# A change to a kernel

A Trainium2 kernel in raw Bass. Each change is traced through the code before it is run; then its result is given, and at the end why.

## The inputs

From the reference program:

~~~python
kernel_name = 'mk_decoder_postln_d1_seqx_r8_eb2bc0'
~~~

The reference program's inputs, by name, type and shape:

~~~text
x: float32 [2, 256, 512]
ctx_4096: float32 [2, 512, 512]
L0_attn_w_attn: float32 [512, 1536]
L0_attn_b_attn: float32 [1536]
L0_attn_w_proj: float32 [512, 512]
L0_attn_b_proj: float32 [512]
L0_xattn_Wq: float32 [512, 4096]
L0_xattn_Wk: float32 [512, 1024]
L0_xattn_Wv: float32 [512, 1024]
L0_xattn_Wo: float32 [4096, 512]
L0_xattn_q_norm_w: float32 [128]
L0_xattn_k_norm_w: float32 [128]
L0_ffn_up: float32 [16, 32, 128]
L0_ffn_down: float32 [16, 128, 32]
L0_ffn_perm: int32 [512]
~~~

## The kernel

This version passes the check below. Parts that the changes do not touch are left out, as marked.

~~~python
from contextlib import ExitStack
import concourse.bass as bass
from concourse import mybir
P = 128
ALU = mybir.AluOpType
ACT = mybir.ActivationFunctionType
AX = mybir.AxisListType
F32 = mybir.dt.float32
F32R = mybir.dt.float32r
I32 = mybir.dt.int32
B, S, D = 2, 256, 512
TOK = B * S
TT = TOK // P
KT = D // P
C = 512
CT = C // P
# ... lines 17 to 21 left out
XH, KVH, HD = 32, 8, 128
GRP = XH // KVH
KEYS = C + S
KTL = KEYS // P
HALF = KEYS // 2
X_SCALE = float(HD) ** -0.5
RMS_EPS = 1e-6
FH, FD, FM = 16, 32, 128
HPT = P // FD
def three_passes(nc, out, a_hi, a_lo, b_hi, b_lo, first, last):
    nc.tensor.matmul(out, a_hi, b_hi, start=first, stop=False)
    nc.tensor.matmul(out, a_hi, b_lo, start=False, stop=False)
    return nc.tensor.matmul(out, a_lo, b_hi, start=False, stop=last)
def f32(ap):
    return ap.bitcast(F32)
class Tensors:
    def __init__(self, nc, ctx):
        self.nc, self.ctx = nc, ctx
    def sb(self, name, shape, dt=F32):
        return self.ctx.enter_context(self.nc.sbuf_tensor(name, shape, dt))
    def sem(self, name):
        return self.ctx.enter_context(self.nc.semaphore(name))
HB = SA_HEADS * B
PER_TILE = P // SA_DIM
LT = S // P
# ... lines 47 to 52 stand in the diff
    order = [("S", 0), ("W", 5), ("V", 0), ("E", (0, 0)), ("V", 1), ("E", (0, 1)), ("V", 2), ("E", (0, 2)), ("CT", 0), ("CX", 0), ("V", 3),
             ("E", (0, 3)), ("R", (0, 0)), ("W", 6), ("R", (0, 1))]
    q = 0
    def parts(count):
        nonlocal q
        for _ in range(count):
            n, r = divmod(q, PARTS)
            if r in (1, 3) and n >= 1:
                order.append(("KT", (n - 1, r // 2)))
            if r == 5 and n + 1 < B * CT:
                order.append(("CT", n + 1))
            order.append(("part", (n, r)))
            if r in (1, 3) and n >= 1:
                order.append(("KX", (n - 1, r // 2)))
            if r == 5 and n + 1 < B * CT:
                order.append(("CX", n + 1))
            q += 1
# ... lines 70 to 105 left out
    order += [("Y", 2), ("Y", 3), ("LN", 2)]
    parts(1)
    order += [("X1", 2), ("LN", 3)]
    parts(1)
# ... lines 110 to 119 stand in the diff
    with ExitStack() as ctx:
        t = Tensors(nc, ctx)
        xT_hi, xT_lo = k.x1_hi, k.x1_lo
# ... lines 123 to 131 stand in the diff
        cols = t.sb("cols", [P, NCOLS])
        nw = t.sb("nw", [P, 1])
        even = t.sb("even", [P, 1])
        odd = t.sb("odd", [P, 1])
# ... lines 136 to 144 stand in the diff
        rinv = t.sb("rinv_self", [P, 2, QUAD, 2])
        stats = t.sb("stats1", [P, TT, 6])
# ... lines 147 to 154 stand in the diff
        k_ms = t.sb("k_ms", [P, KVH])
# ... lines 156 to 163 stand in the diff
        w_in = [t.sem(f"w_in{i}") for i in range(KT)]
# ... lines 165 to 168 left out
        qk_ps, q_out, k_out = t.sem("qk_ps"), t.sem("q_out"), t.sem("k_out")
# ... lines 170 to 173 left out
        p_made, rinv_made, norm_made = t.sem("p_made_self"), t.sem("rinv_made_self"), t.sem("norm_made_self")
# ... lines 175 to 181 left out
        ct_ps, ct_hi, ct_lo = t.sem("ct_ps"), t.sem("ct_hi"), t.sem("ct_lo")
# ... lines 183 to 189 stand in the diff
        block = ctx.enter_context(nc.Block())
        ORDER = order_of_work()
        GH = KVH // 2
        RING, GROUPS = (4, 7), (5, 6)
# ... lines 194 to 201 stand in the diff
                continue
            place[what, a] = at, before[at]
            before[at] = what, a
        def bank_of(what, a):
            if what == "part":
                a = (a[0], a[1] - a[1] % 2)
# ... lines 208 to 213 stand in the diff
        def split_of(p, i):
            if p < 7:
                return w_hi[:, SLOT[p], i, :], w_lo[:, SLOT[p], i, :]
            return k.wq_hi[:, i, :], k.wq_lo[:, i, :]
        @block.sync
        def _(sp):
# ... lines 220 to 247 left out
            for n in range(ROWS):
# ... lines 249 to 254 left out
                if n == B * CT + LT:
                    sp.wait_ge(k_store, 16 * n)
# ... lines 257 to 263 stand in the diff
        @block.gpsimd
        def _(pool):
            nc.gpsimd.memset(ident[:], 0.0).then_inc(const, 1)
            nc.gpsimd.iota(rel, [[1, S]], base=-P, channel_multiplier=-1,
# ... lines 268 to 303 left out
            for what, a in ORDER:
# ... lines 305 to 312 left out
                elif what == "part":
                    n, r = a
                    if r in (3, 5) and n < ROWS:
                        g = r // 2 - 1
# ... lines 317 to 322 stand in the diff
                        .then_inc(rstd_made, 1)
        @block.scalar
        def _(act):
            def weights_hi(p, i):
                act.wait_ge(w_in[i], 16 * (p + 1))
                nc.scalar.activation(split_of(p, i)[0], w_raw[:, i, :], ACT.Copy).then_inc(w_his, 1)
# ... lines 329 to 332 left out
            def exponentials(c, i):
                act.wait_ge(s_half, QUAD * c + i + 1)
                act.wait_ge(s_out, QUAD * c + i + 1)
                for qt, (a, e) in enumerate(((0, P), (P, 3 * P))):
                    nc.scalar.activation(s_sb[:, c % 2, i, a:e], s_sb[:, c % 2, i, a:e], ACT.Exp,
                                         bias=nm[:, c % 2, i, qt:qt + 1], scale=-1.0,
                                         accum_out=rsum[:, c % 2, i, qt:qt + 1]).then_inc(p_made, 1)
            def attention_hi(n):
                b, m, _ = QUADS[2 * n]
                act.wait_ge(o_ps, n + 1)
                nc.scalar.activation(xT_hi[:, m, b * S:(b + 1) * S], bank[:, bank_of("PV", n), 0:S], ACT.Identity,
                                     bias=cols[:, 2 * KT + m:2 * KT + m + 1]).then_inc(at_hi, 1)
            def keys_transposed(n, g):
                act.wait_ge(kt_ps, 2 * n + g + 1)
                if n >= 1:
                    act.wait_ge(k_store, 16 * n)
# ... lines 349 to 354 stand in the diff
                    act.wait_ge(g_ps, 4 * n + g + 1)
                    if n >= 1:
                        act.wait_ge(kt_ps, 2 * n + g - 1)
                    nc.scalar.activation(k_rows[:, w, :].rearrange("p h e -> p (h e)"),
                                         bank[:, bank_of("part", (n, 2 * g)), :], ACT.Copy).then_inc(kg_out, 1)
# ... lines 360 to 388 left out
            for what, a in ORDER:
# ... lines 390 to 413 left out
                elif what == "part":
                    part(*a)
                elif what == "XT":
                    act.wait_ge(x1t_ps, a + 1)
# ... lines 418 to 426 stand in the diff
            nc.vector.memset(minus_half[:], -0.5).then_inc(mask, 1)
# ... lines 428 to 431 left out
            nc.vector.tensor_scalar(odd[:], even[:], -1.0, -SA_SCALE, ALU.mult, ALU.add).then_inc(mask, 1)
# ... lines 433 to 438 left out
                nc.vector.tensor_tensor(cT_lo[:, n % 2, :, :], bank[:, bank_of("CT", n), :].rearrange("p (k t) -> p k t", k=KT),
                                        f32(cT_hi[:, n % 2, :, :]), ALU.subtract).then_inc(ct_lo, 1)
# ... lines 441 to 453 left out
            def take_transposed(c, i):
                if c == 0 and i == 0:
                    dve.wait_ge(xb_made, TT)
                dve.wait_ge(pt_ps, QUAD * c + i + 1)
                nc.vector.tensor_copy(pT[:, c % 2, i, :], bank[:, bank_of("T", (c, i)), 0:3 * P]).then_inc(pt_out, 1)
            def attention_lo(n):
                b, m, _ = QUADS[2 * n]
                w = slice(b * S, (b + 1) * S)
                dve.wait_ge(at_hi, n + 1)
# ... lines 463 to 477 stand in the diff
                    g = r // 2 - 1
                    dve.wait_ge(ksq_made, 2 * n + g + 1)
                    nc.vector.tensor_reduce(k_ss[:, GH * g:GH * (g + 1)], k_sq[:], AX.X, ALU.add).then_inc(kss_made, 1)
                    w = slice(GH * g, GH * (g + 1))
# ... lines 482 to 494 stand in the diff
                                        f32(xT_hi[:, :, tokens(j)]), ALU.subtract).then_inc(xt_lo, 1)
# ... lines 496 to 511 left out
            for what, a in ORDER:
# ... lines 513 to 527 left out
                elif what == "LN":
# ... lines 529 to 536 left out
                    nc.vector.tensor_scalar(var[:, a:a + 1], mv[:, a, 1:2], LN_EPS, None, ALU.add).then_inc(var_made, 1)
                elif what == "XT":
                    dve.wait_ge(x1t_hi, a + 1)
                    nc.vector.tensor_tensor(xT_lo[:, :, tokens(a)],
                                            bank[:, bank_of("XT", a), :].rearrange("p (k t) -> p k t", k=KT),
                                            f32(xT_hi[:, :, tokens(a)]), ALU.subtract).then_inc(x1t_lo, 1)
                elif what == "X1":
# ... lines 544 to 550 stand in the diff
                        nc.vector.tensor_tensor_reduce(out=k.q_sq[:, a, w], in0=bank[:, a, w], in1=k.q[:, a, w],
                                                       scale=1.0, scalar=0.0, op0=ALU.mult, op1=ALU.add,
                                                       accum_out=k.q_ss[:, a * GRP + g:a * GRP + g + 1])\
                            .then_inc(ss_part, 1)
        @block.tensor
        def _(pe):
            def drained(what, a):
                held, i = place[what, a][1]
                if held == "V":
                    pe.wait_ge(v_out, 2 * (i + 1))
                elif held == "T":
                    pe.wait_ge(pt_out, QUAD * i[0] + i[1] + 1)
                elif held == "PV":
                    pe.wait_ge(at_lo, i + 1)
                elif held == "CT":
                    pe.wait_ge(ct_lo, i + 1)
                elif held == "KT":
# ... lines 568 to 579 stand in the diff
                for i in range(KT):
                    last = nc.tensor.transpose(bank[:, j, tokens(i)], x[:, j, i * P:(i + 1) * P], ident[:])
# ... lines 582 to 606 left out
            def scores(c):
                b, m, odds = QUADS[c]
                keys = kT_odd if odds else kT_even
                if c >= 1:
                    pe.wait_ge(s_out, QUAD * c)
                if c < NQ // 2:
                    pe.wait_ge(k_out, m + 1)
                    pe.wait_ge(k_odd_out, m + 1)
                for qt in range(LT):
                    for i in range(QUAD):
                        r = slice(32 * i, 32 * (i + 1))
                        last = nc.tensor.matmul(bank[:, i, qt * P:(2 * qt + 1) * P],
                                                qT[r, m, b * S + qt * P:b * S + (qt + 1) * P],
                                                keys[r, m, b * S:b * S + (qt + 1) * P], start=True, stop=True)
                        if qt == LT - 1:
                            last.then_inc(s_ps, 1)
# ... lines 623 to 626 left out
                    last = nc.tensor.transpose(bank[:, bank_of("T", (c, i)), tokens(j)], s_sb[:, c % 2, i, tokens(j)], ident[:])
# ... lines 628 to 645 left out
                    last = nc.tensor.transpose(bank[:, bank_of("CT", n), tokens(i)], c_raw[:, tokens(i)], ident[:])
# ... lines 647 to 651 left out
                    last = nc.tensor.transpose(bank[:, bank_of("KT", (n, g)), tokens(h)], k_rows[:, GH * g + h, :], ident[:])
# ... lines 653 to 677 left out
            for what, a in ORDER:
# ... lines 679 to 700 left out
                elif what == "XT":
                    pe.wait_ge(x1_made, a + 1)
                    drained("XT", a)
                    for i in range(KT):
                        last = nc.tensor.transpose(bank[:, bank_of("XT", a), tokens(i)], x[:, a, i * P:(i + 1) * P], ident[:])
                    last.then_inc(x1t_ps, 1)
                elif what == "Q":
                    pe.wait_ge(x1t_lo, a + 1)
# ... lines 709 to 720 stand in the diff
FILLERS = ((("W", 2), ("QT", 2), ("QT", 3), ("W", 3)),
           (("Q", 0), None, None, ("Q", 1)),
           (("Q", 2), ("QT", 0), ("QT", 1), ("W", 0)),
# ... lines 724 to 728 left out
class Turn:
    BEFORE = 2
    EACH = UNITS * KTL + 2 * TT + TT
    def __init__(self, i, first=False, more=True, ahead=True):
        self.i, self.first, self.more, self.ahead = i, first, more, ahead
        begin, shift = (self.BEFORE, 0) if first else (self.BEFORE - 2 + self.EACH * i, self.BEFORE - 2)
        shift = self.BEFORE if first else shift
        self.use, self.bank = {}, {}
# ... lines 737 to 756 left out
        order = [("T", 0), ("S", 0), ("T", 1), f[0], f[1], ("T", 2), ("O", 0), ("S", 1), ("T", 3), ("O", 1),
                 ("S", 2), ("T", 4), ("O", 2), ("S", 3), ("T", 5), ("O", 3), f[2], f[3], ("O", 4), ("O", 5)]
# ... lines 759 to 761 left out
    def scalar_order(self, s):
        f = self.fillers(s)
        order = [("T", 0), ("T", 1), ("E", 0), f[0], f[1], ("T", 2), ("T", 3), ("E", 1), ("T", 4), ("E", 2),
                 ("T", 5), ("E", 3), f[2], f[3], ("O", 0)]
        return [e for e in order if e is not None and (e[0] != "E" or self.scored(s))]
    def vector_order(self, s):
        f = self.fillers(s)
        order = [("T", 0), ("M", 0), ("T", 1), ("I", 0), f[0], f[1], ("T", 2), ("M", 1), ("T", 3), ("M", 2), ("I", 1),
# ... lines 770 to 772 left out
        return [e for e in order if e is not None and (e[0] not in "MI" or self.scored(s))]
assert Turn.EACH % RING == 0
def cross_attention(nc, d, k):
# ... lines 776 to 784 stand in the diff
        wo_raw = t.sb("wo_raw", [P, GRP, D])
# ... lines 786 to 820 stand in the diff
                                                       t.sem("x2_made"))
# ... lines 822 to 833 left out
        def first_bank(use):
            return 4 + use % RING
# ... lines 836 to 842 left out
        def columns(b):
            return slice(2 * b * GRP, 2 * (b + 1) * GRP)
        @block.sync
        def _(sp):
            wq_view = d["Wq"].rearrange("(k p) (h n) -> h p k n", p=P, n=D)
            wo_view = d["Wo"].rearrange("(h g p) n -> h p g n", p=HD, g=GRP)
            def load_keys(b, i):
                sp.dma_start(k_raw[b][:], k.kT_dram[i, :, b * KEYS:(b + 1) * KEYS]).then_inc(k_in[b], 16)
            def load_values(b, i):
                sp.dma_start(v_raw[:, b, :], k.v_dram[i, :, b * KEYS:(b + 1) * KEYS]).then_inc(v_in[b], 16)
            def load_wq(i):
                sp.dma_start(wq_raw[:], wq_view[i, :, :, :]).then_inc(wq_in, 16)
# ... lines 855 to 861 stand in the diff
            load_wq(1)
            load_wo(0)
            sp.wait_ge(k_split, 2)
            load_keys(0, 1)
            sp.wait_ge(v_split, 2)
            load_values(0, 1)
            sp.wait_ge(k_split, 4)
# ... lines 869 to 896 left out
        def _(pool):
# ... lines 898 to 922 left out
            def inverse_rms(b, i):
                pool.wait_ge(ms_made, 2 * i + b - 1)
                nc.gpsimd.tensor_tensor(q_inv[:, columns(b)], q_ms[:, columns(b)], minus_half[:, columns(b)], ALU.pow)\
                    .then_inc(inv_made, 1)
            def norm(n, s):
# ... lines 928 to 940 stand in the diff
            nc.gpsimd.tensor_tensor(q_inv[:, columns(1)], q_ms[:, columns(1)], minus_half[:, columns(1)], ALU.pow)\
                .then_inc(first_inv, 1)
            pool.wait_ge(first_q_ps, 2)
# ... lines 944 to 1006 left out
        def _(act):
# ... lines 1008 to 1010 left out
            def split_queries(tt, use, at):
                act.wait_ge(ring_full, use + 1)
                nc.scalar.activation(qT_hi[:, :, tt * P:(tt + 1) * P], bank[:, at, :].rearrange("p (g t) -> p g t", g=GRP),
                                     ACT.Copy).then_inc(qt_his, 1)
            def exponentials(n, u, j, at):
                s = UT * (u % 2) + j
                act.wait_ge(nm_made, n + 1)
# ... lines 1018 to 1031 stand in the diff
            def body(turn):
# ... lines 1033 to 1052 left out
        def _(dve):
# ... lines 1054 to 1072 left out
            def split_queries(tt, i, at):
                dve.wait_ge(qt_his, TT * i + tt + 1)
                w = slice(tt * P, (tt + 1) * P)
                nc.vector.tensor_tensor(qT_lo[:, :, w], bank[:, at, :].rearrange("p (g t) -> p g t", g=GRP),
                                        f32(qT_hi[:, :, w]), ALU.subtract).then_inc(ring_out, 1)
            def shift(n, u, j, at):
                s = UT * (u % 2) + j
                dve.wait_ge(s_full, n + 1)
                nc.vector.reduce_max(mx[:, s:s + 1], bank[:, at:at + 2, 0:HALF], AX.XY)\
                    .then_inc(mx_made, 1)
                dve.wait_ge(mx_made, n + 1)
                nc.vector.tensor_scalar(nm[:, s:s + 1], mx[:, s:s + 1], q_rms[:, column(u, j)], -1.0,
                                        ALU.mult, ALU.mult).then_inc(nm_made, 1)
            def invert_sum(n, u, j):
                s = UT * (u % 2) + j
                dve.wait_ge(exp_made, n + 1)
                nc.vector.reciprocal(rinv[:, s:s + 1], rsum[:, s:s + 1]).then_inc(rinv_made, 1)
# ... lines 1090 to 1104 stand in the diff
                nc.vector.bn_aggr(k.mv[:, 0, i, :], k.stats[:, i, :]).then_inc(x_mv, 1)
                dve.wait_ge(x_mv, i + 1)
                nc.vector.tensor_scalar(k.var[:, i:i + 1], k.mv[:, 0, i, 1:2], LN_EPS, None, ALU.add).then_inc(var_made, 1)
            def normalise(i):
# ... lines 1109 to 1122 stand in the diff
                    w = slice(g * HD, (g + 1) * HD)
                    nc.vector.tensor_tensor_reduce(out=q_sq[:, 2 + r, w], in0=bank[:, FIRST_Q[r], w], in1=q[:, 2 + r, w],
                                                   scale=1.0, scalar=0.0, op0=ALU.mult, op1=ALU.add,
                                                   accum_out=q_ss[:, (2 + r) * GRP + g:(2 + r) * GRP + g + 1])\
                        .then_inc(first_ss, 1)
            dve.wait_ge(first_ss, 2 * GRP)
# ... lines 1129 to 1176 left out
        def _(pe):
# ... lines 1178 to 1186 left out
            def transposed_queries(tt, i, use, at, first=False):
                if not first:
                    pe.wait_ge(q_out, TT * i + tt + 1 - TT)
                elif tt >= 2:
                    pe.wait_ge(first_q_out, tt - 1)
                if not (first and use < RING):
                    ring_free(use)
# ... lines 1194 to 1204 stand in the diff
                        last = nc.tensor.matmul(bank[:, at + c, 0:HALF], a_hi[:, g, w],
                                                k_part[:, b, c * HALF:(c + 1) * HALF], start=start, stop=stop)
                last.then_inc(s_full, 1)
            def output(tt, i, use, at):
                pe.wait_ge(o_out, UNITS * i + 2 * (tt // 2) + 2)
                w = slice(tt * P, (tt + 1) * P)
                ring_free(use)
                for g in range(GRP):
# ... lines 1213 to 1231 stand in the diff
                    u, b = (s + 1) % UNITS, s // 2
                    for what, a in turn.tensor_order(s):
                        use, at = turn.use.get((s, what, a)), turn.bank.get((s, what, a))
                        if what == "S":
                            if turn.first and s == 0 and a < 2:
                                pe.wait_ge(first_ss, GRP * (a + 1))
# ... lines 1238 to 1282 left out
def feed_forward(nc, d, k):
    with ExitStack() as ctx:
# ... lines 1285 to 1289 left out
        xT_hi = t.sb("x2T_hi", [P, KT, TOK], F32R)
        xT_lo = t.sb("x2T_lo", [P, KT, TOK], F32R)
# ... lines 1292 to 1298 left out
        shift = t.sb("ln_shift", [P, TT])
        yT_hi = t.sb("yT_hi", [P, KT, TOK], F32R)
        yT_lo = t.sb("yT_lo", [P, KT, TOK], F32R)
        x, bank, ident, gather, scatter = k.x, k.bank, k.ident, k.gather, k.scatter
# ... lines 1303 to 1316 left out
        def tokens(j):
            return slice(j * P, (j + 1) * P)
# ... lines 1319 to 1413 left out
        def _(pe):
# ... lines 1415 to 1487 left out
            scatter_group(2, range(TT))
# ... lines 1489 to 1494 stand in the diff
        k = Kept()
        k.x = t.sb("x_rows", [P, TT, D])
        k.x1_hi = t.sb("x1_hi", [P, KT, TOK], F32R)
        k.x1_lo = t.sb("x1_lo", [P, KT, TOK], F32R)
        k.wq_raw = t.sb("wq_raw", [P, KT, D])
        k.wq_hi = t.sb("wq_hi", [P, KT, D], F32R)
        k.wq_lo = t.sb("wq_lo", [P, KT, D], F32R)
        k.q = t.sb("q_rows", [P, TT, D])
        k.q_sq = t.sb("q_sq", [P, TT, D])
        k.k_raw0 = t.sb("xk_raw0", [P, KEYS])
        k.k_in = [t.sem("xk_in0"), t.sem("xk_in1")]
        k.k_store, k.v_store = t.sem("k_store"), t.sem("v_store")
        k.q_ss = t.sb("q_ss", [P, TT * GRP])
        k.q_ms = t.sb("q_ms", [P, TT * GRP])
        k.q_inv = t.sb("q_inv", [P, TT * GRP])
        k.q_rms = t.sb("q_rms", [P, TT * GRP])
        k.minus_half = t.sb("minus_half", [P, TT * GRP])
# ... lines 1512 to 1514 left out
        k.rstd = t.sb("rstd", [P, 2 * TT])
# ... lines 1516 to 1526 stand in the diff
        "Wv": "L0_xattn_Wv", "Wo": "L0_xattn_Wo", "q_norm": "L0_xattn_q_norm_w", "k_norm": "L0_xattn_k_norm_w",
# ... lines 1528 to 1541 left out
~~~

## The check

Each version is built for the chip and then run in the instruction-level simulator with its race detector on. The run must end, and the outputs must be finite and agree with the reference within bounds. A version can fail by a data race, a semaphore race, a deadlock, NaN or inf, wrong values, a read of memory that it has not written, or a refusal by the build. The simulator fills memory that was never written with NaN and refuses most reads of bytes that still belong to an earlier tile. The race detector takes semaphore waits and drains, with what follows from them, as order. Queue order serves between TensorE's matmuls and transposes, except in the row-tile case below; on another engine it does not order a compute instruction's write after an earlier compute instruction's read, whatever the distance. It also counts as data races, when nothing orders them, two engines on one PSUM bank and 32-partition quadrant, reads included; two matmuls from different row tiles of one tiling mode into one bank and quadrant; and two Pool instructions in which different Q7 cores both read or both write the same 16 partitions, the cores being counted from each operand's start partition. A wait on an engine's compute instruction covers its earlier compute instructions. Most reads of SBUF or PSUM bytes last written under another tensor's name are refused, padding included.

## Change 1, to the kernel above

~~~diff
--- before.py
+++ after.py
@@ -47,6 +47,7 @@
 ROWS = B * (CT + LT)
 PARTS = 8
 QUAD = 4
+UT = 4
 QUADS = [(b, m, odd) for b in range(B) for m in range(KT) for odd in range(2)]
 NQ = len(QUADS)
 def order_of_work():
@@ -110,10 +111,30 @@
     order += [("XT", 2), ("X1", 3)]
     parts(max(0, (B * CT + 2) * PARTS - q))
     order += [("XT", 3), ("W", 8)]
-    parts(ROWS * PARTS - q)
+    parts(2)
     order.append(("Q", 0))
-    parts(5)
-    order.append(("Q", 1))
+    parts(2)
+    order += [("Q", 1), ("QM", 0)]
+    for i in range(2):
+        parts(1)
+        order.append(("QT", i))
+    parts(2)
+    order.append(("QM", 1))
+    parts(2)
+    order.append(("KS", 0))
+    for j in range(UT):
+        order.append(("XS", j))
+        parts(1)
+        order.append(("XM", j))
+        if j > 0:
+            order.append(("XI", j - 1))
+        order.append(("XE", j))
+    parts(1)
+    order.append(("XI", UT - 1))
+    parts(max(0, ROWS * PARTS - q))
+    parts(4)
+    order.append(("Q", 2))
+    parts(1)
     assert q == ROWS * PARTS + 5
     return order
 def self_attention_and_keys(nc, d, k):
@@ -123,9 +144,9 @@
         w_raw = k.wq_raw
         w_hi = t.sb("w_hi", [P, 4, KT, D], F32R)
         w_lo = t.sb("w_lo", [P, 4, KT, D], F32R)
+        qT, kT_even, kT_odd, bias, s_sb, pT, cT_hi, cT_lo = k.of_first_stage
         SLOT = (0, 1, 2, 3, 0, 1, 2)
         ON_VECTOR, ON_POOL = (0, 1, 2, 4, 6, 8), (3, 5, 7)
-        kT_odd = t.sb("kT_odd", [P, KT, TOK])
         padded = [v[:].rearrange("p t (g e) -> p t g e", e=2 * SA_DIM) for v in (k.q_sq, k.q)]
         NCOLS = 3 * KT + 2
         col_rows = t.sb("col_rows", [NCOLS, P])
@@ -136,9 +157,6 @@
         even_bias = t.sb("even_bias", [P, KT])
         minus_half = k.minus_half
         c_raw, rel = k.k_raw0[:, 0:D], k.k_raw0[:, D:D + S]
-        bias = t.sb("alibi", [P, QUAD, S])
-        s_sb = t.sb("s_self", [P, 2, QUAD, 3 * P])
-        pT = t.sb("pT_self", [P, 2, QUAD, 3 * P])
         proj_bias = pT[:, 0, 0:2, :].rearrange("p i t -> p (i t)")[:, 0:D]
         nm = t.sb("nm_self", [P, 2, QUAD, 2])
         rsum = t.sb("rsum_self", [P, 2, QUAD, 2])
@@ -147,8 +165,6 @@
         mv = t.sb("mv1", [P, TT, 2])
         var = t.sb("var1", [P, TT])
         rstd = t.sb("rstd1", [P, TT])
-        cT_hi = t.sb("cT_hi", [P, 2, KT, P], F32R)
-        cT_lo = t.sb("cT_lo", [P, 2, KT, P], F32R)
         k_rows = t.sb("k_rows", [P, KVH, HD])
         k_sq = t.sb("k_sq", [P, KVH // 2, HD])
         k_ss = t.sb("k_ss", [P, KVH])
@@ -156,8 +172,6 @@
         k_inv = t.sb("k_inv", [P, KVH])
         kT_st = t.sb("kT_st", [P, KVH, P])
         v_st = t.sb("v_st", [P, KVH, HD])
-        qT = t.sb("qT", [P, KT, TOK])
-        kT_even = t.sb("kT_even", [P, KT, TOK])
         x, bank, ident = k.x, k.bank, k.ident
         bias_in, proj_bias_in = t.sem("bias_in"), t.sem("proj_bias_in")
         x_in = [t.sem(f"x_in{j}") for j in range(TT)]
@@ -183,7 +197,7 @@
         g_ps = t.sem("group_ps")
         kg_out, ksq_made, kss_made, kms_made = t.sem("kg_out"), t.sem("ksq_made"), t.sem("kss_made"), t.sem("kms_made")
         kinv_made, knrm_made = t.sem("kinv_made"), t.sem("knrm_made")
-        vg_out = t.sem("vg_out")
+        vg_out, vg_late = t.sem("vg_out"), t.sem("vg_late")
         kt_ps, kt_out = t.sem("kt_ps"), t.sem("kt_out")
         q_ps, q_rows_out, ss_part = t.sem("q_ps_cross"), t.sem("q_rows_out"), t.sem("ss_part1")
         k_store, v_store = k.k_store, k.v_store
@@ -194,8 +208,8 @@
         before = {4: ("V", 0), 7: ("V", 3), 5: ("V", 1), 6: ("V", 2)}
         place = {}
         for what, a in ORDER:
-            if what in ("T", "PV", "CT", "KT", "XT"):
-                at = RING[sum(1 for e in place if e[0] in ("T", "PV", "CT", "KT", "XT")) % 2]
+            if what in ("T", "PV", "CT", "KT", "XT", "QT"):
+                at = RING[sum(1 for e in place if e[0] in ("T", "PV", "CT", "KT", "XT", "QT")) % 2]
             elif what == "Y" or what == "part" and a[1] % 2 == 0 and a[0] < ROWS:
                 at = GROUPS[sum(1 for e in place if e[0] in ("Y", "part")) % 2]
             else:
@@ -208,6 +222,11 @@
             return place[what, a][0]
         def tokens(j):
             return slice(j * P, (j + 1) * P)
+        def half_keys(p):
+            return slice(p * HALF, (p + 1) * HALF)
+        def first_tile(j):
+            g, tt = j // 2, j % 2
+            return g, tt, slice(tt * GRP + g, tt * GRP + g + 1)
         def rows_of(n):
             b, j = (n % B, n // B) if n < B * CT else ((n - B * CT) // LT, CT + (n - B * CT) % LT)
             return b * KTL + j
@@ -257,7 +276,10 @@
                     sp.wait_ge(bias_made, QUAD * NQ)
                     sp.wait_ge(ct_ps, B * CT)
                     sp.dma_start(k.k_raw0[:], k.kT_dram[0, :, 0:KEYS]).then_inc(k.k_in[0], 16)
-                sp.wait_ge(vg_out, 2 * n + 2)
+                    sp.wait_ge(v_store, 16 * n)
+                    sp.dma_start(k.v_raw[:, 0, :], k.v_dram[0, :, 0:KEYS]).then_inc(k.v_in[0], 16)
+                sp.wait_ge(vg_out, n + 1)
+                sp.wait_ge(vg_late, n + 1)
                 sp.dma_start(v_view[:, :, rows_of(n), :], v_st[:]).then_inc(v_store, 16)
                 sp.wait_ge(kt_out, 2 * n + 2)
                 sp.dma_start(k_view[:, :, rows_of(n), :], kT_st[:]).then_inc(k_store, 16)
@@ -317,6 +339,17 @@
                         w = slice(GH * g, GH * (g + 1))
                         pool.wait_ge(kms_made, 2 * n + g + 1)
                         nc.gpsimd.tensor_tensor(k_inv[:, w], k_ms[:, w], minus_half[:, w], ALU.pow).then_inc(kinv_made, 1)
+                        pool.wait_ge(kinv_made, 2 * n + g + 1)
+                        nc.gpsimd.tensor_tensor(k_rows[:, w, :], k_rows[:, w, :], k_inv[:, w].rearrange("p (h a) -> p h a", a=1)
+                                                .to_broadcast([P, GH, HD]), ALU.mult).then_inc(knrm_made, 1)
+                elif what == "QM" and a == 0:
+                    pool.wait_ge(k.first_ms, 1)
+                    nc.gpsimd.tensor_tensor(k.q_inv[:, 0:2 * GRP], k.q_ms[:, 0:2 * GRP], minus_half[:, 0:2 * GRP], ALU.pow)\
+                        .then_inc(k.first_inv, 1)
+                elif what == "XI":
+                    pool.wait_ge(k.rinv_made, a + 1)
+                    nc.gpsimd.tensor_scalar(k.prob[:, a, :], k.prob[:, a, :], k.rinv[:, a:a + 1], 1.0, ALU.mult, ALU.mult)\
+                        .then_inc(k.prob_made, 1)
                 elif what == "LN":
                     pool.wait_ge(var_made, a + 1)
                     nc.gpsimd.tensor_tensor(rstd[:, a:a + 1], var[:, a:a + 1], minus_half[:, 0:1], ALU.pow)\
@@ -349,6 +382,12 @@
                 nc.scalar.activation(kT_st[:, GH * g:GH * (g + 1), :].rearrange("p h e -> p (h e)"),
                                      bank[:, bank_of("KT", (n, g)), :], ACT.Copy, scale=nw[:]).then_inc(kt_out, 1)
             def part(n, r):
+                if r == 0 and n >= 1:
+                    act.wait_ge(g_ps, 4 * n)
+                    if n >= 2:
+                        act.wait_ge(v_store, 16 * (n - 1))
+                    nc.scalar.activation(v_st[:, GH:KVH, :].rearrange("p h e -> p (h e)"),
+                                         bank[:, bank_of("part", (n - 1, 6)), :], ACT.Copy).then_inc(vg_late, 1)
                 if r in (2, 4) and n < ROWS:
                     g = r // 2 - 1
                     w = slice(GH * g, GH * (g + 1))
@@ -418,9 +457,25 @@
                     nc.scalar.activation(xT_hi[:, :, tokens(a)],
                                          bank[:, bank_of("XT", a), :].rearrange("p (k t) -> p k t", k=KT), ACT.Copy)\
                         .then_inc(x1t_hi, 1)
-                elif what == "Q":
+                elif what == "Q" and a < 2:
                     act.wait_ge(q_ps, a + 1)
                     nc.scalar.activation(k.q[:, a, :], bank[:, a, :], ACT.Copy).then_inc(q_rows_out, 1)
+                elif what == "QT":
+                    act.wait_ge(k.ring_full, a + 1)
+                    nc.scalar.activation(k.qT_hi[:, :, tokens(a)],
+                                         bank[:, bank_of("QT", a), :].rearrange("p (g t) -> p g t", g=GRP), ACT.Copy)\
+                        .then_inc(k.qt_his, 1)
+                elif what == "KS":
+                    act.wait_ge(k.k_in[0], 16)
+                    for p in range(2):
+                        nc.scalar.activation(k.k_hi[:, 0, half_keys(p)], k.k_raw0[:, half_keys(p)], ACT.Copy)\
+                            .then_inc(k.first_hi, 1)
+                elif what == "XE":
+                    act.wait_ge(k.nm_made, a + 1)
+                    at = 2 * (a % 2)
+                    nc.scalar.activation(k.prob[:, a, :].rearrange("p (a e) -> p a e", a=2), bank[:, at:at + 2, 0:HALF],
+                                         ACT.Exp, bias=k.nm[:, a:a + 1], scale=k.q_rms[:, first_tile(a)[2]],
+                                         accum_out=k.rsum[:, a:a + 1]).then_inc(k.exp_made, 1)
         @block.vector
         def _(dve):
             nc.vector.memset(even[:], 0.0).then_inc(mask, 1)
@@ -463,15 +518,13 @@
                 nc.vector.scalar_tensor_tensor(out=xT_lo[:, m, w], in0=bank[:, bank_of("PV", n), 0:S],
                                                scalar=cols[:, 2 * KT + m:2 * KT + m + 1], in1=f32(xT_hi[:, m, w]),
                                                op0=ALU.add, op1=ALU.subtract).then_inc(at_lo, 1)
-            def take_values(n, g):
-                dve.wait_ge(g_ps, 4 * n + g + 3)
+            def take_values(n):
+                dve.wait_ge(g_ps, 4 * n + 3)
                 if n >= 1:
                     dve.wait_ge(v_store, 16 * n)
-                nc.vector.tensor_copy(v_st[:, GH * g:GH * (g + 1), :].rearrange("p h e -> p (h e)"),
-                                      bank[:, bank_of("part", (n, 4 + 2 * g)), :]).then_inc(vg_out, 1)
+                nc.vector.tensor_copy(v_st[:, 0:GH, :].rearrange("p h e -> p (h e)"),
+                                      bank[:, bank_of("part", (n, 4)), :]).then_inc(vg_out, 1)
             def part(n, r):
-                if r == 0 and n >= 1:
-                    take_values(n - 1, 1)
                 if n == ROWS:
                     return
                 if r in (3, 5):
@@ -482,13 +535,7 @@
                     dve.wait_ge(kss_made, 2 * n + g + 1)
                     nc.vector.tensor_scalar(k_ms[:, w], k_ss[:, w], 1.0 / HD, RMS_EPS, ALU.mult, ALU.add).then_inc(kms_made, 1)
                 if r == 6:
-                    take_values(n, 0)
-                if r in (5, 7):
-                    g = r // 2 - 2
-                    w = slice(GH * g, GH * (g + 1))
-                    dve.wait_ge(kinv_made, 2 * n + g + 1)
-                    nc.vector.tensor_tensor(k_rows[:, w, :], k_rows[:, w, :], k_inv[:, w].rearrange("p (h a) -> p h a", a=1)
-                                            .to_broadcast([P, GH, HD]), ALU.mult).then_inc(knrm_made, 1)
+                    take_values(n)
             for j in range(TT):
                 dve.wait_ge(xt_hi, j + 1)
                 nc.vector.tensor_tensor(xT_lo[:, :, tokens(j)], bank[:, j, :].rearrange("p (k t) -> p k t", k=KT),
@@ -544,7 +591,36 @@
                     dve.wait_ge(rstd_made, a + 1)
                     nc.vector.tensor_scalar(x[:, a, :], x[:, a, :], mv[:, a, 0:1], rstd[:, a:a + 1],
                                             ALU.subtract, ALU.mult).then_inc(x1_made, 1)
-                elif what == "Q":
+                elif what == "QT":
+                    dve.wait_ge(k.qt_his, a + 1)
+                    nc.vector.tensor_tensor(k.qT_lo[:, :, tokens(a)],
+                                            bank[:, bank_of("QT", a), :].rearrange("p (g t) -> p g t", g=GRP),
+                                            f32(k.qT_hi[:, :, tokens(a)]), ALU.subtract).then_inc(k.ring_out, 1)
+                elif what == "QM" and a == 0:
+                    dve.wait_ge(ss_part, 2 * GRP)
+                    nc.vector.tensor_scalar(k.q_ms[:, 0:2 * GRP], k.q_ss[:, 0:2 * GRP], 1.0 / HD, RMS_EPS, ALU.mult, ALU.add)\
+                        .then_inc(k.first_ms, 1)
+                elif what == "QM":
+                    dve.wait_ge(k.first_inv, 1)
+                    nc.vector.tensor_scalar(k.q_rms[:, 0:2 * GRP], k.q_inv[:, 0:2 * GRP], X_SCALE, None, ALU.mult)\
+                        .then_inc(k.first_rms, 1)
+                    dve.wait_ge(k.first_rms, 1)
+                elif what == "KS":
+                    for p in range(2):
+                        dve.wait_ge(k.first_hi, p + 1)
+                        nc.vector.tensor_tensor(k.k_lo[:, 0, half_keys(p)], k.k_raw0[:, half_keys(p)],
+                                                f32(k.k_hi[:, 0, half_keys(p)]), ALU.subtract).then_inc(k.k_split, 1)
+                elif what == "XM":
+                    at = 2 * (a % 2)
+                    dve.wait_ge(k.s_full, a + 1)
+                    nc.vector.reduce_max(k.mx[:, a:a + 1], bank[:, at:at + 2, 0:HALF], AX.XY).then_inc(k.mx_made, 1)
+                    dve.wait_ge(k.mx_made, a + 1)
+                    nc.vector.tensor_scalar(k.nm[:, a:a + 1], k.mx[:, a:a + 1], k.q_rms[:, first_tile(a)[2]], -1.0,
+                                            ALU.mult, ALU.mult).then_inc(k.nm_made, 1)
+                elif what == "XI":
+                    dve.wait_ge(k.exp_made, a + 1)
+                    nc.vector.reciprocal(k.rinv[:, a:a + 1], k.rsum[:, a:a + 1]).then_inc(k.rinv_made, 1)
+                elif what == "Q" and a < 2:
                     dve.wait_ge(q_rows_out, a + 1)
                     for g in range(GRP):
                         w = slice(g * HD, (g + 1) * HD)
@@ -568,12 +644,16 @@
                     pe.wait_ge(kt_out, 2 * i[0] + i[1] + 1)
                 elif held == "XT":
                     pe.wait_ge(x1t_lo, i + 1)
+                elif held == "QT":
+                    pe.wait_ge(k.ring_out, i + 1)
                 elif held == "Y":
                     pe.wait_ge(y_sum, i + 1)
                 elif i[1] < 4:
                     pe.wait_ge(kg_out, 2 * i[0] + i[1] // 2 + 1)
+                elif i[1] == 4:
+                    pe.wait_ge(vg_out, i[0] + 1)
                 else:
-                    pe.wait_ge(vg_out, 2 * i[0] + i[1] // 2 - 1)
+                    pe.wait_ge(vg_late, i[0] + 1)
             pe.wait_ge(const, 4)
             for j in range(TT):
                 pe.wait_ge(x_in[j], 16)
@@ -709,12 +789,34 @@
                     if a == 0:
                         pe.wait_ge(s_out, QUAD * NQ)
                         pe.wait_ge(w_los, 6 * KT)
+                    if a == 2:
+                        pe.wait_ge(k.exp_made, 3)
+                    at = a % 2
                     for i in range(KT):
-                        last = three_passes(nc, bank[:, a, :], xT_hi[:, i, tokens(a)], xT_lo[:, i, tokens(a)],
+                        last = three_passes(nc, bank[:, at, :], xT_hi[:, i, tokens(a)], xT_lo[:, i, tokens(a)],
                                             k.wq_hi[:, i, :], k.wq_lo[:, i, :], i == 0, i == KT - 1)
-                    last.then_inc(q_ps, 1)
+                    last.then_inc(q_ps if a < 2 else k.first_q_ps, 1)
+                elif what == "QT":
+                    pe.wait_ge(q_rows_out, a + 1)
+                    drained("QT", a)
+                    for g in range(GRP):
+                        last = nc.tensor.transpose(bank[:, bank_of("QT", a), tokens(g)], k.q[:, a, g * HD:(g + 1) * HD], ident[:])
+                    last.then_inc(k.ring_full, 1)
+                elif what == "XS":
+                    g, tt, _ = first_tile(a)
+                    if a == 0:
+                        pe.wait_ge(k.ring_out, 2)
+                        pe.wait_ge(k.k_split, 2)
+                        pe.wait_ge(ss_part, 2 * GRP)
+                    elif a >= 2:
+                        pe.wait_ge(k.exp_made, a - 1)
+                    for a_hi, k_part, start, stop in ((k.qT_hi, k.k_hi, True, False), (k.qT_hi, k.k_lo, False, False),
+                                                      (k.qT_lo, k.k_hi, False, True)):
+                        for p in range(2):
+                            last = nc.tensor.matmul(bank[:, 2 * (a % 2) + p, 0:HALF], a_hi[:, g, tokens(tt)],
+                                                    k_part[:, 0, half_keys(p)], start=start, stop=stop)
+                    last.then_inc(k.s_full, 1)
 UNITS = 2 * B
-UT = 4
 TILES = UNITS * UT
 PIECE = 4
 RING = 3
@@ -776,9 +878,6 @@
     with ExitStack() as ctx:
         t = Tensors(nc, ctx)
         k_raw = (k.k_raw0, t.sb("xk_raw1", [P, KEYS]))
-        v_raw = t.sb("xv_raw", [P, B, KEYS])
-        k_hi = t.sb("xk_hi", [P, B, KEYS], F32R)
-        k_lo = t.sb("xk_lo", [P, B, KEYS], F32R)
         v_hi = t.sb("xv_hi", [P, B, KEYS], F32R)
         v_lo = t.sb("xv_lo", [P, B, KEYS], F32R)
         wq_raw, wq_hi, wq_lo = k.wq_raw, k.wq_hi, k.wq_lo
@@ -786,35 +885,28 @@
         wo_hi = t.sb("wo_hi", [P, GRP, D], F32R)
         wo_lo = t.sb("wo_lo", [P, GRP, D], F32R)
         q, q_sq, q_ss, q_ms, q_inv, q_rms, minus_half = k.q, k.q_sq, k.q_ss, k.q_ms, k.q_inv, k.q_rms, k.minus_half
-        qT_hi = t.sb("qT_hi", [P, GRP, TOK], F32R)
-        qT_lo = t.sb("qT_lo", [P, GRP, TOK], F32R)
-        prob = t.sb("prob", [P, 2 * UT, KEYS])
-        mx = t.sb("x_mx", [P, 2 * UT])
-        nm = t.sb("x_nm", [P, 2 * UT])
-        rsum = t.sb("x_rsum", [P, 2 * UT])
-        rinv = t.sb("x_rinv", [P, 2 * UT])
         pT_hi = t.sb("pT_hi", [P, KTL, UT * P], F32R)
         pT_lo = t.sb("pT_lo", [P, KTL, UT * P], F32R)
         oT_hi = t.sb("oT_hi", [P, GRP, TOK], F32R)
         oT_lo = t.sb("oT_lo", [P, GRP, TOK], F32R)
         x, bank, ident = k.x, k.bank, k.ident
-        k_in = k.k_in
-        v_in = [t.sem("xv_in0"), t.sem("xv_in1")]
+        qT_hi, qT_lo, k_hi, k_lo, v_raw = k.qT_hi, k.qT_lo, k.k_hi, k.k_lo, k.v_raw
+        prob, mx, nm, rsum, rinv = k.prob, k.mx, k.nm, k.rsum, k.rinv
+        k_in, v_in = k.k_in, k.v_in
         wq_in, wo_in = t.sem("wq_in"), t.sem("wo_in")
         piece_hi = t.sem("piece_hi")
-        k_split, v_split, wq_split, wo_split = t.sem("xk_split"), t.sem("xv_split"), t.sem("wq_split"), t.sem("wo_split")
-        ring_full = t.sem("ring_full")
-        ring_out = t.sem("ring_out")
-        q_out, qt_his = t.sem("xq_out"), t.sem("qt_his")
+        k_split, ring_full, ring_out = k.k_split, k.ring_full, k.ring_out
+        v_split, wq_split, wo_split = t.sem("xv_split"), t.sem("wq_split"), t.sem("wo_split")
+        q_out, qt_his = t.sem("xq_out"), k.qt_his
         ss_part, ms_made = t.sem("ss_part"), t.sem("ms_made")
-        first_ss, first_ms = t.sem("first_ss"), t.sem("first_ms")
-        first_hi, first_inv, first_rms = t.sem("first_keys_hi"), t.sem("first_inv"), t.sem("first_rms")
-        first_q_ps, first_q_out = t.sem("first_q_ps"), t.sem("first_q_out")
+        first_ss, first_ms = t.sem("first_ss"), k.first_ms
+        first_inv, first_rms = k.first_inv, k.first_rms
+        first_q_ps, first_q_out = k.first_q_ps, t.sem("first_q_out")
         FIRST_Q = (0, 3)
-        flag, begun = t.sb("flag", [P, 1]), t.sem("begun")
+        flag, begun = k.flag, t.sem("begun")
         inv_made, rms_made = t.sem("inv_made"), t.sem("rms_made")
-        s_full, mx_made, nm_made = t.sem("s_full"), t.sem("x_mx_made"), t.sem("x_nm_made")
-        exp_made, rinv_made, prob_made = t.sem("exp_made"), t.sem("x_rinv_made"), t.sem("prob_made")
+        s_full, mx_made, nm_made = k.s_full, k.mx_made, k.nm_made
+        exp_made, rinv_made, prob_made = k.exp_made, k.rinv_made, k.prob_made
         pt_his = t.sem("pt_his")
         o_full, o_his, o_out = t.sem("o_full"), t.sem("o_his"), t.sem("o_out")
         x_stats, x_mv, var_made, rstd_made, x2_made = (t.sem("x_stats"), t.sem("x_mv"), t.sem("x_var"), t.sem("x_rstd"),
@@ -855,7 +947,6 @@
             def load_wo(i):
                 sp.dma_start(wo_raw[:], wo_view[i, :, :, :]).then_inc(wo_in, 16)
             sp.wait_ge(k.v_store, 16 * ROWS)
-            load_values(0, 0)
             sp.wait_ge(k.k_store, 16 * ROWS)
             load_keys(1, 0)
             load_values(1, 0)
@@ -928,13 +1019,8 @@
                 wait_alone(rinv_made, n + 1)
                 nc.gpsimd.tensor_scalar(prob[:, s, :], prob[:, s, :], rinv[:, s:s + 1], 1.0, ALU.mult, ALU.mult)\
                     .then_inc(prob_made, 1)
-            pool.wait_ge(first_ms, 1)
-            nc.gpsimd.tensor_tensor(q_inv[:, columns(0)], q_ms[:, columns(0)], minus_half[:, columns(0)], ALU.pow)\
-                .then_inc(first_inv, 1)
             for p in range(2):
                 values(0, p, 0, p)
-            for j in range(UT):
-                norm(j, j)
             for p in range(2):
                 keys(1, p, 0, 2 + p)
             pool.wait_ge(first_ms, 2)
@@ -1018,14 +1104,6 @@
                 nc.scalar.activation(prob[:, s, :].rearrange("p (a e) -> p a e", a=2),
                                      bank[:, at:at + 2, 0:HALF], ACT.Exp, bias=nm[:, s:s + 1],
                                      scale=q_rms[:, column(u, j)], accum_out=rsum[:, s:s + 1]).then_inc(exp_made, 1)
-            for tt in range(2):
-                split_queries(tt, tt, first_bank(tt))
-            act.wait_ge(k_in[0], 16)
-            for p in range(2):
-                w = slice(p * HALF, (p + 1) * HALF)
-                nc.scalar.activation(k_hi[:, 0, w], k_raw[0][:, w], ACT.Copy).then_inc(first_hi, 1)
-            for j in range(UT):
-                exponentials(j, 0, j, 2 * j)
             for r in range(2):
                 act.wait_ge(first_q_ps, r + 1)
                 nc.scalar.activation(q[:, 2 + r, :], bank[:, FIRST_Q[r], :], ACT.Copy).then_inc(first_q_out, 1)
@@ -1090,15 +1168,6 @@
             def add_output(tt, use, at):
                 dve.wait_ge(ring_full, use + 1)
                 nc.vector.tensor_tensor(x[:, tt, :], bank[:, at, :], x[:, tt, :], ALU.add).then_inc(ring_out, 1)
-            nc.vector.tensor_scalar(q_ms[:, columns(0)], q_ss[:, columns(0)], 1.0 / HD, RMS_EPS, ALU.mult, ALU.add)\
-                .then_inc(first_ms, 1)
-            for tt in range(2):
-                split_queries(tt, 0, first_bank(tt))
-            for p in range(2):
-                w = slice(p * HALF, (p + 1) * HALF)
-                dve.wait_ge(first_hi, p + 1)
-                nc.vector.tensor_tensor(k_lo[:, 0, w], k_raw[0][:, w], f32(k_hi[:, 0, w]), ALU.subtract)\
-                    .then_inc(k_split, 1)
             def statistics(i):
                 nc.vector.bn_stats(k.stats[:, i, :], x[:, i, :]).then_inc(x_stats, 1)
                 dve.wait_ge(x_stats, i + 1)
@@ -1109,14 +1178,6 @@
                 dve.wait_ge(rstd_made, i + 1)
                 nc.vector.tensor_scalar(x[:, i, :], x[:, i, :], k.mv[:, 0, i, 0:1], k.rstd[:, i:i + 1],
                                         ALU.subtract, ALU.mult).then_inc(x2_made, 1)
-            dve.wait_ge(first_inv, 1)
-            nc.vector.tensor_scalar(q_rms[:, columns(0)], q_inv[:, columns(0)], X_SCALE, None, ALU.mult).then_inc(first_rms, 1)
-            dve.wait_ge(first_rms, 1)
-            for j in range(UT + 1):
-                if j < UT:
-                    shift(j, 0, j, 2 * j)
-                if j > 0:
-                    invert_sum(j - 1, 0, j - 1)
             for r in range(2):
                 dve.wait_ge(first_q_out, r + 1)
                 for g in range(GRP):
@@ -1194,11 +1255,10 @@
                 for g in range(GRP):
                     last = nc.tensor.transpose(bank[:, at, g * P:(g + 1) * P], q[:, tt, g * HD:(g + 1) * HD], ident[:])
                 last.then_inc(ring_full, 1)
-            def scores(n, u, j, at, early=False):
+            def scores(n, u, j, at):
                 g, tt = tile_of(u, j)
                 b, w = u // 2, slice(tt * P, (tt + 1) * P)
-                if not early:
-                    pe.wait_ge(exp_made, n - 1)
+                pe.wait_ge(exp_made, n - 1)
                 for a_hi, k_part, start, stop in ((qT_hi, k_hi, True, False), (qT_hi, k_lo, False, False),
                                                   (qT_lo, k_hi, False, True)):
                     for c in range(2):
@@ -1213,19 +1273,12 @@
                     last = three_passes(nc, bank[:, at, :], oT_hi[:, g, w], oT_lo[:, g, w],
                                         wo_hi[:, g, :], wo_lo[:, g, :], g == 0, g == GRP - 1)
                 last.then_inc(ring_full, 1)
-            for tt in range(2):
-                transposed_queries(tt, 0, tt, first_bank(tt), first=True)
-            pe.wait_ge(ring_out, Turn.BEFORE)
-            pe.wait_ge(k_split, 2)
-            for j in range(UT):
-                scores(j, 0, j, 2 * j, early=True)
-            for r in range(2):
-                pe.wait_ge(exp_made, r + 1)
-                w = slice((2 + r) * P, (3 + r) * P)
-                for m in range(KT):
-                    last = three_passes(nc, bank[:, FIRST_Q[r], :], k.x1_hi[:, m, w], k.x1_lo[:, m, w],
-                                        wq_hi[:, m, :], wq_lo[:, m, :], m == 0, m == KT - 1)
-                last.then_inc(first_q_ps, 1)
+            pe.wait_ge(exp_made, UT)
+            w = slice(3 * P, 4 * P)
+            for m in range(KT):
+                last = three_passes(nc, bank[:, FIRST_Q[1], :], k.x1_hi[:, m, w], k.x1_lo[:, m, w],
+                                    wq_hi[:, m, :], wq_lo[:, m, :], m == 0, m == KT - 1)
+            last.then_inc(first_q_ps, 1)
             def body(turn):
                 i = turn.i
                 for s in range(UNITS):
@@ -1489,6 +1542,32 @@
             scatter_group(3, range(TT))
 class Kept:
     pass
+def handed_on(nc, k, ctx):
+    t = Tensors(nc, ctx)
+    with ExitStack() as early:
+        first = Tensors(nc, early)
+        k.of_first_stage = (first.sb("qT", [P, KT, TOK]), first.sb("kT_even", [P, KT, TOK]),
+                            first.sb("kT_odd", [P, KT, TOK]), first.sb("alibi", [P, QUAD, S]),
+                            first.sb("s_self", [P, 2, QUAD, 3 * P]), first.sb("pT_self", [P, 2, QUAD, 3 * P]),
+                            first.sb("cT_hi", [P, 2, KT, P], F32R), first.sb("cT_lo", [P, 2, KT, P], F32R))
+    k.qT_hi = t.sb("qT_hi", [P, GRP, TOK], F32R)
+    k.qT_lo = t.sb("qT_lo", [P, GRP, TOK], F32R)
+    k.k_hi = t.sb("xk_hi", [P, B, KEYS], F32R)
+    k.k_lo = t.sb("xk_lo", [P, B, KEYS], F32R)
+    k.prob = t.sb("prob", [P, 2 * UT, KEYS])
+    k.v_raw = t.sb("xv_raw", [P, B, KEYS])
+    k.mx = t.sb("x_mx", [P, 2 * UT])
+    k.nm = t.sb("x_nm", [P, 2 * UT])
+    k.rsum = t.sb("x_rsum", [P, 2 * UT])
+    k.rinv = t.sb("x_rinv", [P, 2 * UT])
+    t.sb("rest_of_first_stage", [P, 4 * KT * P - B * KEYS - 8 * UT])
+    k.v_in = [t.sem("xv_in0"), t.sem("xv_in1")]
+    k.ring_full, k.ring_out, k.qt_his = t.sem("ring_full"), t.sem("ring_out"), t.sem("qt_his")
+    k.k_split, k.first_hi = t.sem("xk_split"), t.sem("first_keys_hi")
+    k.first_ms, k.first_inv, k.first_rms = t.sem("first_ms"), t.sem("first_inv"), t.sem("first_rms")
+    k.first_q_ps = t.sem("first_q_ps")
+    k.s_full, k.mx_made, k.nm_made = t.sem("s_full"), t.sem("x_mx_made"), t.sem("x_nm_made")
+    k.exp_made, k.rinv_made, k.prob_made = t.sem("exp_made"), t.sem("x_rinv_made"), t.sem("prob_made")
 def build(nc, d):
     with ExitStack() as ctx:
         t = Tensors(nc, ctx)
@@ -1516,11 +1595,14 @@
         k.gather = k.wq_hi
         k.scatter = k.wq_lo
         k.ident = t.sb("ident", [P, P])
+        k.flag = t.sb("flag", [P, 1])
         k.bank = ctx.enter_context(nc.psum_tensor("bank", [P, 8, 512], F32))
         k.kT_dram = nc.dram_tensor("kT_by_head", [KVH, HD, B * KEYS], F32, kind="Internal").ap()
         k.v_dram = nc.dram_tensor("v_by_head", [KVH, P, B * KEYS], F32, kind="Internal").ap()
-        self_attention_and_keys(nc, d, k)
-        cross_attention(nc, d, k)
+        with ExitStack() as both:
+            handed_on(nc, k, both)
+            self_attention_and_keys(nc, d, k)
+            cross_attention(nc, d, k)
         feed_forward(nc, d, k)
 _INS = {"x": "x", "ctx": "ctx_4096", "w_attn": "L0_attn_w_attn", "b_attn": "L0_attn_b_attn",
         "w_proj": "L0_attn_w_proj", "b_proj": "L0_attn_b_proj", "Wq": "L0_xattn_Wq", "Wk": "L0_xattn_Wk",
~~~

### Trace

1. The hunks, in order:
 - `order_of_work`: `UT` moves up; the tail gains `Q`, `QM`, `QT`, `KS`, `XS/XM/XI/XE`.
 - `self_attention_and_keys`: eight buffers now come from `k.of_first_stage`; `vg_late` is new; `QT` joins the ring of banks 4 and 7.
 - sync: an early `v_raw[:, 0, :]` load.
 - Pool: `k_rows` normalisation, `QM`, `XI`.
 - Scalar: upper value half, `QT`, `KS`, `XE`.
 - Vector: `take_values` halved, plus `QT`, `QM`, `KS`, `XM`, `XI`.
 - Tensor: `drained` cases, `Q` 2 in bank 0, `QT`, `XS`.
 - `cross_attention`: matching prologue removed, names taken from `k`.
 - `handed_on`, `build`: overlaid allocation, `k.flag`.

2. Overlay, in bytes per partition. First stage: qT 8192, kT_even 8192, kT_odd 8192, alibi 4096, s_self 12288, pT_self 12288, cT_hi 4096, cT_lo 4096, in all 61440. Handed on: qT_hi 8192, qT_lo 8192, k_hi 6144, k_lo 6144, prob 24576, v_raw 6144, four of 32, filler (2048-1536-32)*4 = 1920, again 61440. So qT_hi lies on qT, qT_lo on kT_even, k_hi on kT_odd, k_lo on the kT_odd tail and alibi, prob slots 0..3 exactly on s_self, v_raw on cT_hi and half of cT_lo, and mx/nm/rsum/rinv in cT_lo slot 1.

3. Does an early write overtake an old reader? PE `Q` 0 waits `s_out` for QUAD*NQ and follows all self-attention reads. `QT` on Scalar waits `ring_full`, incremented later on PE, so qT is free; Vector's qT_lo waits `qt_his`. Scalar's k_hi comes after that same wait. Vector's k_lo over alibi is a write after reads, which its queue alone does not order, but it waits `first_hi`, behind Scalar, PE and `s_out`. `XE` writes s_self bytes after `nm_made`, behind `s_full`. The proj_bias bytes in pT_self start at prob slot 4, untouched here. Closed.

4. v_raw[:, 0, :] takes 3072 bytes of cT_hi. It is issued at n = B*CT+LT = 10 after `sp.wait_ge(v_store, 16 * n)`, 160. Rows 0..9 are then stored, and context rows 0..7, the readers of cT_hi, are finished. Rows 8 and 9 map to b=0, tiles 4 and 5, so `v_dram[0, :, 0:KEYS]` is fully written. mx is written after `s_full`, behind PE's last cT_lo read.

5. Are those bytes read under the right name? k_hi and k_lo halves of 384 fill 768 columns; `ring_out` 2 and `k_split` 2 precede `XS` 0. Each prob slot is fully written by `XE` before `XI`. The load feeding `KS` needs `k_store` 160, thus KT(9,1), issued at part index 83; `KS` is at 90. No circular wait.

6. Count of parts, starting from q=80: 2+2+2+2+2+4+1 = 15 gives 95, then 1, 4, 1 gives 101, and ROWS*PARTS+5 = 101. The earlier calls that could make q exceed 80 are left out; the `max(0, ...)` before aims at 80.

7. Values. Vector row n writes the low half after `g_ps` 4n+3 and `v_store` 16n. Scalar at part (n,0) writes row n-1's upper half after `g_ps` 4n and, from n=2, `v_store` 16(n-1). Row 0: part (1,0), `g_ps` 4. Row 5: part (6,0), `g_ps` 24, `v_store` 80. Row 11: part (12,0), `g_ps` 48, `v_store` 176. Sync waits both counters at n+1. `drained` maps group 4 to `vg_out` and 6 to `vg_late`, each i[0]+1. Scalar performs part (12,0), since only its later branches test `n < ROWS`.

8. Could PE wait for a Scalar step behind one waiting on PE? The upper copy sits at the same ORDER position that Vector used, and PE's need for that bank falls no earlier than before. Every added wait points to an earlier entry or an earlier engine step of the same entry.

9. Pool's normalisation: it waits `kinv_made` before reading k_inv. Rewriting k_inv for row n+1 must follow the previous read; `kms_made` goes back through `kss_made`, `ksq_made`, `kg_out`, to Scalar's `kt_ps` 2n+g-1 form, and PE's key transposes consume `knrm_made`. The PE wait line itself is left out, but its semaphore and counts are unchanged. Operands are SBUF and start at partition 0, so the cross-core warning of the Trainium skill's GPSIMD page finds no differing core: each core works on its own 16 partitions.

10. PSUM. `XS` 0 uses banks 0,1 after `ss_part` 8, so Scalar and Vector reads of `Q` 0 and 1 are over. `XS` 1 uses 2,3 freed by `s_out`. `XS` 2 waits `exp_made` 1, `XS` 3 waits 2. `Q` 2 in bank 0 waits 3, which is `XE` 2. Cross-stage Q 3 in bank 3 waits 4. `QT` has Vector follow Scalar by `qt_his`; reuse waits `ring_out`. The Trainium skill's PSUM page counts even two readers on one bank and quadrant as a collision; these chains separate them.

11. Statistics: DVE writes q_ms after `ss_part` 8, Pool waits `first_ms` 1, DVE waits `first_inv` 1 then `first_rms` 1. The later prologue waits 2 on `first_ms` and on `first_q_ps`, both reachable: one increment in each stage. `first_tile` gives (0,0),(0,1),(1,0),(1,1); `tile_of` is left out, though `output` pairs tokens by tt//2, which agrees.

12. Stage boundary: ring use 2 goes to bank 6 without `ring_free`. The removed PE prologue read q and wrote bank 4 with no wait of its own, so ordering at the block boundary already exists there; every new first-stage instruction lies before it. Ring counters enter at 2, matching `BEFORE = 2`.

13. Space is near the limit. Kept large: 8192+16384+24576+16384+3072+512 = 69120. First stage: 61440+65536+14336+512 = 141824, with about 672 of small ones, padded. Cross stage: 61440+12288+3072+24576+24576+16384 = 142336. With about 600 of small kept tensors the peak is about 212200 of about 212,800. The first-stage set only gained flag, and cross remains below it.

14. No fault is found. The riskiest new access is Vector's k_lo write onto alibi, closed by `dve.wait_ge(k.first_hi, p + 1)`. Residual doubt lies in the left-out order lines and the tight space. A pass is the forecast.

Verdict before the run: it passes the check (chance of passing: 82 in 100).

### Result

The version failed with a data race.

~~~text
RaceCondition: Single-core race (core 0)
WRITE(oT_lo) without proper synchronization with prior op READ(kT_st) that updates k_store to 192, but this WRITE only waited on k_store >= 176. The prior op is SDMA packets on HWDGE queue of SP (qSPDynamicHW) engines 0,1,2,3,4,5,6,7,8,9,10,11,12,13,14,15 (#77 on engine 0).
Prior Instruction I-208 :  SP DMACopy wait:S[kt_out]>=24 out=[dt.float32@kT_by_head_set+1408:[[1536, 128], [196608, 8], [1, 128]]] in=[dt.float32@kT_st_set:[[1024, 128], [128, 8], [1, 128]]] queue=qSPDynamicHW mode=Copy oob_is_err=True cce_op=AluOpType.bypass single_packet=False ant_dge_precooked=True  update:S[k_store]+=16
Current Instruction I-5315 : DVE TensorTensor wait:S[o_his]>=1 out=[dt.float32r@oT_lo_set:[[2048, 128], [512, 2], [1, 256]]] in=[dt.float32@bank_set+3584:[[4096, 128], [1, 512]], dt.float32@oT_hi_set:[[2048, 128], [512, 2], [1, 256]]] op=AluOpType.subtract  update:S[o_out]++1
~~~

## Trying a fix

The message sets Vector's `oT_lo` write (I-5315) against SP's last `kT_st` store (I-208, `kt_out` 24). That store takes `k_store` to 192; the write is ordered only after 176. Small tensors included, `kT_st` likely starts some 72.9 KB past the shared region, inside `oT_lo` at 72704 to 80896; most of `v_st` lies there too. Before the change, `load_values(0, 0)` followed row 11's stores on the same SP queue. Packets that share a ring write after earlier reads, so `v_in[0]` likely carried that order to every consumer of the values. The added `sp.dma_start(k.v_raw[:, 0, :]` issues at n = 10, before those stores, and loses it. Sync's later waits on 192 do not bind Vector. A repair must order `oT_hi` and `oT_lo` writes after both final counts. Scalar's prologue suffices, because Vector waits `o_his`.

~~~diff
--- before.py
+++ after.py
@@ -1108,4 +1108,6 @@
                 act.wait_ge(first_q_ps, r + 1)
                 nc.scalar.activation(q[:, 2 + r, :], bank[:, FIRST_Q[r], :], ACT.Copy).then_inc(first_q_out, 1)
+            act.wait_ge(k.v_store, 16 * ROWS)
+            act.wait_ge(k.k_store, 16 * ROWS)
             def body(turn):
                 i = turn.i
~~~

Scalar reaches its turns only after both store counts stand at 192, and `o_his` carries that to Vector's `oT_lo` writes. Both counts are final, so no later increment can race with the waits. Row 11's stores need only first-stage steps, so no circular wait arises, and no space is added. The remaining risk is another overlay that lost the old `v_in[0]` order and does not pass through Scalar, such as Pool's value pieces on `w_hi`; `XI` 3 appears to cover those. Chance of passing: 82 in 100.

The patched version passed the check.

The run confirms that the two waits close the race, and no second fault shows; the patched version was not run on a chip. The patch cures the fault and keeps the early load. It holds all of Scalar's turn work back, where only the writes on `kT_st` and `v_st` need it. The try asks for more than is needed when it says that a repair must order the `oT_hi` writes too and must take both final counts: by the printed shapes `oT_hi` ends at 72704, before `kT_st` and `v_st` begin, and order through a later DMA, as described below, would also serve. That `v_in[0]` carried the old order rests on left-out waits, as "likely" says, and no run tested it; nor was the `v_store` wait tested alone.

## Why change 1 failed

A compute write over bytes that a DMA issued by SP still reads needs order after that read: through the DMA's full completion count, as the Trainium skill's DMA page has it, or through a wait for a later DMA whose writes follow the reads in every ring that the earlier one uses. In the kernel before the change `load_values(0, 0)` stood behind the last stores on SP's queue, which likely protected the overlaid bytes. The patch takes the full counts instead, which also cover `v_st`. A chip has the same missing order and could store wrong keys, although the long gap makes that unlikely (not run).

The trace in hindsight. No step visited the place. Step 2 mapped only the 61440-byte overlay, and step 3 tested only that. The private tensors allocated after it were summed in step 13 merely for space, never laid over one another. Laying out `kT_st` and `oT_lo` from their printed shapes gives the overlap before any run.

Step 12's argument from the stage boundary was made for PE's use of the ring banks and says nothing of a DMA that is still reading. Step 4 checked the early `v_raw` load for its own bytes and did not ask what the removed `load_values(0, 0)` had ordered. Issued behind row 11's stores, it could stand for the end of their reads; issued at n = 10, it cannot. Step 14 is false where it finds no fault, and the access that it calls the riskiest, the `k_lo` write, was not the one that raced.

Step 13's "about 672 of small ones, padded" holds if each small tensor is padded to a multiple of 32 bytes, and puts `kT_st` at 72864. Without padding it starts at 72724. Either start lies inside `oT_lo`.

In the kernel before the change the printed shapes put `kT_st` at about 117780 to 121876, under `pT_lo` rather than `oT_lo`. An overlap was there too, so what kept it safe was worth a question before the load was moved.

To carry over. When a change moves tensors in a stacked allocation or issues a DMA earlier, recompute the offsets of every tensor left behind in both stages, and for each new overlap find what orders the writer after the last use of the old bytes. Where that use is a DMA's read, the order can be a wait for its full count, or for a later DMA that is still issued behind it and whose writes follow its reads in every ring that it uses.
